# A change to a kernel

A Trainium2 kernel in raw Bass. Each change is traced through the code before it is run; then its result is given, and at the end why.

## The inputs

From the reference program:

~~~python
kernel_name = 'mk_flamingo_gated_d1_seqx_r4_c4e83a'
~~~

The reference program's inputs, by name, type and shape:

~~~text
x: float32 [8, 512, 256]
ctx_1024: float32 [8, 512, 256]
g_xattn: float32 [1]
g_ffn: float32 [1]
L0_xattn_Wq: float32 [256, 256]
L0_xattn_Wk: float32 [256, 256]
L0_xattn_Wv: float32 [256, 256]
L0_xattn_Wo: float32 [256, 256]
L0_ffn_Wg: float32 [256, 8]
L0_ffn_bg: float32 [8]
L0_ffn_W1: float32 [8, 256, 256]
L0_ffn_b1: float32 [8, 256]
L0_ffn_W2: float32 [8, 256, 256]
L0_ffn_b2: float32 [8, 256]
~~~

## The kernel

This version passes the check below.

~~~python
from contextlib import ExitStack
import concourse.bass as bass
from concourse import mybir
ALU = mybir.AluOpType
ACT = mybir.ActivationFunctionType
AX = mybir.AxisListType
F32 = mybir.dt.float32
BF16 = mybir.dt.bfloat16
I32 = mybir.dt.int32
U32 = mybir.dt.uint32
P = 128
D = 256
KC = D // P
H = 16
EPS = 1e-5
GB = 4
T8 = 8
T_DVE = 2
E = 8
DE = D + E
RING = 8
ROW = D + 4
C_ID, C_TRI, C_MASK, C_REV, C_BASE, C_TRI8 = 0, P, 2 * P, 2 * P + 8, 2 * P + 16, 2 * P + 24
C_TOK = C_TRI8 + 64
C_NUM = C_TOK + 32
C_BLK = C_NUM + E * 32
C_END = C_BLK + 4
def wait(eng, sem, value):
    if isinstance(value, int) and value <= 0:
        return
    eng.wait_ge(sem, value)
def wait_apart(eng, sem, value, passed):
    if isinstance(value, int) and value <= 0:
        return
    eng.wait_ge(sem, value)
    eng.sem_inc(passed, 1)
class Steps:
    def __init__(self, eng, sem, call, per_call):
        self.eng, self.sem, self.base, self.per, self.at = eng, sem, call * per_call, per_call, 0
    def then(self, ins, passed=None):
        ins.then_inc(self.sem, 1)
        self.at += 1
        assert self.at <= self.per
        if passed is None:
            self.eng.wait_ge(self.sem, self.base + self.at)
        else:
            wait_apart(self.eng, self.sem, self.base + self.at, passed)
def flamingo_block(nc, x, x_t, ctx_t, g_x, g_f, w_kv, w_qg, w_o, wo_t, bg, w1b, w2, b2, consts, out):
    tokens = x.shape[0]
    tiles = tokens // P
    pairs = tiles // 2
    region = P + tokens
    blocks = tiles + E - 1
    x_v = x.rearrange("(p j) d -> p j d", p=P)
    rows = nc.dram_tensor("routed_rows", (E * region, ROW), F32).ap()
    with ExitStack() as stack:
        def sb(name, shape, dt=F32):
            return stack.enter_context(nc.sbuf_tensor("sb_" + name, shape, dt))
        def ps(name, shape):
            return stack.enter_context(nc.psum_tensor("ps_" + name, shape, F32))
        def sem(name):
            return stack.enter_context(nc.semaphore(name))
        cst = sb("cst", [P, C_END])
        wkv = sb("wkv", [P, 2, KC, D])
        wqg = sb("wqg", [P, KC, DE])
        wqg_c = sb("wqg_c", [P, KC, DE])
        wo_sb = sb("wo", [P, KC, D])
        wog = sb("wog", [P, KC, DE])
        mean_w = sb("mean_w", [P, P])
        bg_sb = sb("bg", [P, E])
        w2_sb = sb("w2", [P, E, KC, D])
        b2_sb = sb("b2", [P, E, D])
        gates = sb("gates", [P, 2])
        tg = sb("tg", [P, 2])
        gelu_0 = sb("gelu_0", [P, 2])
        tri = sb("tri", [P, P], BF16)
        ones = sb("ones", [P, P], BF16)
        neg_half = sb("neg_half", [P, 2])
        x_sb = sb("x", [P, tiles, D])
        ct = sb("ct", [P, KC, 2, P])
        st = sb("st", [P, 2, 6])
        mv = sb("mv", [P, 2, 2])
        ve = sb("ve", [P, 2])
        rstd = sb("rstd", [P, 2])
        xt = sb("xt", [P, KC, 2, P])
        q_n = sb("q_n", [P, 2, D])
        xg = sb("xg", [P, pairs, 2, E])
        y_q = sb("y_q", [P, 32, H])
        y_k = sb("y_k", [P, 32, H])
        y_v = sb("y_v", [P, 32, H])
        qt = sb("qt", [P, 32, H])
        kt = sb("kt", [P, 32, H])
        vt = sb("vt", [P, 32, H])
        kb = sb("kb", [P, 32, T8, H])
        vb = sb("vb", [P, 32, T8, H])
        mx = sb("mx", [P, 2, 32])
        pe_x = sb("pe_x", [P, 2, 512])
        sm = sb("sm", [P, 2, 32])
        rs = sb("rs", [P, 2, 32])
        rt = sb("rt", [P, 2, 32])
        at = sb("at", [P, 2, GB, 4, H])
        om = sb("om", [P, 2, H, 32])
        cn = sb("cn", [P, 2, H, H])
        ot = sb("ot", [P, KC, 2, P])
        xs = [sb(f"xs_{i}", [P, 2, ROW]) for i in range(2)]
        st1 = sb("st1", [P, 2, 6])
        ve1 = sb("ve1", [P, 2])
        lg = sb("lg", [P, 2, E])
        lm = sb("lm", [P, 2])
        le = sb("le", [P, 2, E])
        lw = sb("lw", [P, 2])
        oh = sb("oh", [P, 2, E])
        oh_b = sb("oh_b", [P, 2, E], BF16)
        base = sb("base", [P, E])
        rb = sb("rb", [P, 2, E])
        tot = sb("tot", [P, 2, E])
        pos = sb("pos", [P, 2])
        pos_i = sb("pos_i", [P, 2], U32)
        pad_row = sb("pad_row", [P, ROW])
        nbm = sb("nbm", [P, E, 32])
        nb = sb("nb", [P, E])
        cmm = sb("cmm", [P, E, E])
        cum = sb("cum", [P, 2, E])
        org = sb("org", [P, E])
        fin = sb("fin", [P, E])
        past = sb("past", [P, 2, E])
        mine = sb("mine", [P, 2, E])
        at_row = sb("at_row", [P, 2, E])
        slack = sb("slack", [P, E])
        lap = sb("lap", [P, 2])
        lap_d = sb("lap_d", [P, 2, 32], BF16)
        skip = sb("skip", [P, 64])
        tab_f = sb("tab_f", [P, 2, 2, 32])
        tab_t = sb("tab_t", [P, 2, 64])
        tab = sb("tab", [P, 2, 64], I32)
        w1_sb = [sb(f"w1_{i}", [P, KC * D + KC]) for i in range(RING)]
        xb = [sb(f"xb_{i}", [P, ROW]) for i in range(RING)]
        xbn = [sb(f"xbn_{i}", [P, D]) for i in range(2)]
        xbt = [sb(f"xbt_{i}", [P, KC, P]) for i in range(2)]
        ht = [sb(f"ht_{i}", [P, KC, P]) for i in range(2)]
        yo = [sb(f"yo_{i}", [P, D]) for i in range(2)]
        yf = [sb(f"yf_{i}", [P, D]) for i in range(2)]
        tok_i = [sb(f"tok_i_{i}", [P, 1], U32) for i in range(2)]
        tr = [ps(f"tr{i}", [P, 512]) for i in range(2)]
        pr = ps("pr", [P, 1024])
        so = ps("so", [P, 1024])
        qg = ps("qg", [P, 1024])
        rank_ps = qg[:, DE:DE + 4 * E]
        cst_in, gate_in, late_in = sem("cst_in"), sem("gate_in"), sem("late_in")
        wk_in, wv_in, wq_in, wo_in = sem("wk_in"), sem("wv_in"), sem("wq_in"), sem("wo_in")
        x_in, xt_in, ct_in = sem("x_in"), sem("xt_in"), sem("ct_in")
        setup_step, consts_ok, zero_ok = sem("setup_step"), sem("consts_ok"), sem("zero_ok")
        tanh_ok, mean_done, wqg_ok = sem("tanh_ok"), sem("mean_done"), sem("wqg_ok")
        wog_done, wog_ok = sem("wog_done"), sem("wog_ok")
        passed_dve, passed_pool = sem("passed_dve"), sem("passed_pool")
        ln_step, ln_var, ln_pow, qn_done = sem("ln_step"), sem("ln_var"), sem("ln_pow"), sem("qn_done")
        q_done, k_done, v_done = sem("q_done"), sem("k_done"), sem("v_done")
        yq_out, yk_out, yv_out = sem("yq_out"), sem("yk_out"), sem("yv_out")
        qt_done, kt_done, vt_done = sem("qt_done"), sem("kt_done"), sem("vt_done")
        qt_out, kt_out, vt_out = sem("qt_out"), sem("kt_out"), sem("vt_out")
        kb_done, vb_done = sem("kb_done"), sem("vb_done")
        score_done = sem("score_done")
        max_done, sub_done, exp_done = sem("max_done"), sem("sub_done"), sem("exp_done")
        at_done, at_out = sem("at_done"), sem("at_out")
        sum_done, inv_done, rt_done = sem("sum_done"), sem("inv_done"), sem("rt_done")
        av_done = sem("av_done")
        om_done = sem("om_done")
        cn_done, ot_done, ot_out, wo_done = sem("cn_done"), sem("ot_done"), sem("ot_out"), sem("wo_done")
        res_step, res_var, res_pow = sem("res_step"), sem("res_var"), sem("res_pow")
        pick_step, oh_done, rank_done = sem("pick_step"), sem("oh_done"), sem("rank_done")
        pos_step, rank_read, pos_done = sem("pos_step"), sem("rank_read"), sem("pos_done")
        routed = sem("routed")
        pad_in = sem("pad_in")
        tab_step, tab_done = sem("tab_step"), sem("tab_done")
        lap_done, lap_spread = sem("lap_done"), sem("lap_spread")
        xb_in = [sem(f"xb_in{i}") for i in range(RING)]
        w1_in = [sem(f"w1_in{i}") for i in range(RING)]
        xbn_done, xbt_done, xbt_out = sem("xbn_done"), sem("xbt_done"), sem("xbt_out")
        h_done, gelu_done = sem("h_done"), sem("gelu_done")
        y_done, yb_done, yf_done = sem("y_done"), sem("yb_done"), sem("yf_done")
        stored = [sem(f"stored{i}") for i in range(2)]
        ident = cst[:, C_ID:C_ID + P]
        block = stack.enter_context(nc.Block())
        def slots(eng, pre, slot):
            pre()
            slot(0, 0)
            slot(1, 1)
            with eng.Fori(1, pairs // 2 - 1) as turn:
                slot(2 * turn, 0)
                slot(2 * turn + 1, 1)
            for k in range(pairs - 2, pairs + 2):
                slot(k, k % 2)
        def has(k, shift):
            return not isinstance(k, int) or 0 <= k + shift < pairs
        def block_slots(eng, slot, skew):
            for b in range(RING):
                slot(b, b, 0)
            with eng.Fori(1, blocks // RING) as turn:
                for q in range(RING):
                    slot(RING * turn + q, q, turn)
            for b in range(blocks - blocks % RING, blocks + skew):
                slot(b, b % RING, b // RING)
        def divide(eng, n, s):
            if s == 0:
                eng.wait_ge(rt_done, n + 1)
                wait(eng, ot_done, n)
            ins = eng.tensor_tensor(cn[:, s], om[:, s, :, 0:H],
                                    rt[:, s, 0:H].unsqueeze(1).broadcast_to([P, H, H]), ALU.mult)
            if s == 1:
                ins.then_inc(cn_done, 1)
        def fetch_w1(eng, b, q):
            ex = eng.value_load(tab[0:1, 1, bass.ds(b, 1)], min_val=0, max_val=E - 1)
            wait(eng, gelu_done, b - RING + 1)
            eng.dma_start(w1_sb[q][:], w1b[bass.ds(ex, 1)].rearrange("a p f -> p (a f)")).then_inc(w1_in[q], 16)
        @block.sync
        def _(sp):
            def load_x(n):
                sp.wait_ge(x_in, 16 * n)
                sp.dma_start(x_sb[:, bass.ds(2 * n, 2), :], x_v[:, bass.ds(2 * n, 2), :]).then_inc(x_in, 16)
            def load(n):
                if has(n, 1):
                    load_x(n + 1)
                sp.wait_ge(v_done, n)
                sp.dma_start(ct[:].rearrange("p a b c -> p (a b c)"),
                             ctx_t[bass.ds(n, 1)].rearrange("a p f -> p (a f)")).then_inc(ct_in, 16)
                sp.wait_ge(q_done, n)
                sp.dma_start(xt[:].rearrange("p a b c -> p (a b c)"),
                             x_t[bass.ds(n, 1)].rearrange("a p f -> p (a f)")).then_inc(xt_in, 16)
            sp.dma_start(ct[:].rearrange("p a b c -> p (a b c)"), ctx_t[0]).then_inc(ct_in, 16)
            sp.dma_start(wkv[:, 0], w_kv[:, 0]).then_inc(wk_in, 16)
            sp.dma_start(wkv[:, 1], w_kv[:, 1]).then_inc(wv_in, 16)
            sp.dma_start(wqg[:], w_qg).then_inc(wq_in, 16)
            sp.dma_start(cst[:], consts).then_inc(cst_in, 16)
            sp.dma_start(x_sb[:, 0:2, :], x_v[:, 0:2, :]).then_inc(x_in, 16)
            sp.dma_start(xt[:].rearrange("p a b c -> p (a b c)"), x_t[0]).then_inc(xt_in, 16)
            sp.dma_start(gates[:, 0:1], g_x.partition_broadcast(P)).then_inc(gate_in, 16)
            sp.dma_start(gates[:, 1:2], g_f.partition_broadcast(P)).then_inc(gate_in, 16)
            sp.dma_start(bg_sb[:], bg.partition_broadcast(P)).then_inc(gate_in, 16)
            sp.dma_start(wo_sb[:], w_o).then_inc(wo_in, 16)
            sp.dma_start(wog[:, :, 0:D], wo_t).then_inc(wo_in, 16)
            load_x(1)
            load(1)
            load(2)
            sp.wait_ge(consts_ok, 1)
            sp.dma_start(rows.rearrange("(e r) w -> r e w", e=E)[0:P],
                         pad_row[:].unsqueeze(1).broadcast_to([P, E, ROW])).then_inc(pad_in, 16)
            sp.dma_start(w2_sb[:], w2).then_inc(late_in, 16)
            sp.dma_start(b2_sb[:].rearrange("p e d -> p (e d)"), b2.partition_broadcast(P)).then_inc(late_in, 16)
            with sp.Fori(3, pairs - 1) as n:
                load(n)
            load(pairs - 1)
            sp.wait_ge(tab_done, 1)
            sp.wait_ge(routed, 32 * pairs)
            sp.wait_ge(pad_in, 16)
            def fetch(b, q, turn):
                row = sp.value_load(tab[0:1, 0, bass.ds(b, 1)], min_val=0, max_val=(E - 1) * region + tokens)
                wait(sp, yf_done, b - RING + 1)
                sp.dma_start(xb[q][:], rows[bass.ds(row, P), :]).then_inc(xb_in[q], 16)
                if not isinstance(b, int) or b >= RING:
                    fetch_w1(sp, b, q)
            block_slots(sp, fetch, 0)
            for i in range(2):
                sp.wait_ge(stored[i], 16 * ((blocks + 1 - i) // 2))
        @block.tensor
        def _(pe):
            def project(src, w, dst, width, done):
                for s in range(2):
                    for kc in range(KC):
                        last = pe.matmul(dst[:, s * 512:s * 512 + width] if width > D else dst[:, s * D:(s + 1) * D],
                                         lhsT=src[:, kc, s, :], rhs=w[:, kc, :],
                                         start=(kc == 0), stop=(kc == KC - 1))
                    if done is wo_done:
                        last.then_inc(done, 1)
                if done is not wo_done:
                    last.then_inc(done, 1)
            def pr_read(n, out_sem):
                if isinstance(n, int) and n < 3:
                    wait(pe, out_sem, n)
                else:
                    pe.wait_ge(res_step, 4 * (n - 3) + 2)
            def project_k(n):
                pe.wait_ge(ct_in, 16 * (n + 1))
                pr_read(n, yk_out)
                project(ct, wkv[:, 0], pr[:, 512:1024], D, k_done)
            def project_v(n):
                pr_read(n, yv_out)
                project(ct, wkv[:, 1], pr[:, 0:512], D, v_done)
            def project_q(n):
                pe.wait_ge(xt_in, 16 * (n + 1))
                wait(pe, qn_done, n)
                wait(pe, yq_out, n)
                wait(pe, rank_read, n - 2)
                project(xt, wqg_c, qg, DE, q_done)
            def transpose_y(y, bank, done):
                for g in range(GB):
                    last = pe.transpose(tr[bank][:, g * P:(g + 1) * P],
                                        y[:, T8 * g:T8 * (g + 1), :].rearrange("p t h -> p (t h)"), ident)
                last.then_inc(done, 1)
            def transpose_k(n):
                pe.wait_ge(yk_out, n + 1)
                wait(pe, qt_out, n)
                transpose_y(y_k, 0, kt_done)
            def transpose_v(n):
                pe.wait_ge(yv_out, n + 1)
                wait(pe, vt_out, n)
                wait(pe, ot_out, n - 1)
                transpose_y(y_v, 1, vt_done)
            def transpose_q(n):
                pe.wait_ge(yq_out, n + 1)
                pe.wait_ge(kt_out, n + 1)
                wait(pe, at_out, 2 * n - 1)
                transpose_y(y_q, 0, qt_done)
            def scores(n):
                pe.wait_ge(qt_out, n + 1)
                pe.wait_ge(kb_done, 2 * n + 2)
                if isinstance(n, int) and n == 0:
                    pe.wait_ge(zero_ok, 1)
                for s in range(2):
                    wait(pe, om_done, 2 * n - 1 + s if not isinstance(n, int) or n > 0 else 0)
                    for g in range(GB):
                        for c in range(4):
                            i = (g * 4 + c) * 2 + s
                            q = s * 512 + g * P
                            last = pe.matmul(so[32 * c:32 * c + H, q:q + P], lhsT=qt[:, i, :],
                                             rhs=kb[:, i, :, :].rearrange("p t j -> p (t j)"),
                                             start=True, stop=True)
                    last.then_inc(score_done, 1)
            def transpose_a(n, s, more):
                pe.wait_ge(exp_done, 2 * n + s + 1)
                if more:
                    pe.wait_ge((kt_out, vt_out)[s], n + 2)
                elif s == 1:
                    pe.wait_ge(ot_out, n)
                for g in range(GB):
                    last = pe.transpose(tr[s][:, g * P:(g + 1) * P],
                                        pe_x[:, s, g * P:(g + 1) * P], ident)
                last.then_inc(at_done, 1)
            def values(n, s):
                pe.wait_ge(vb_done, n + 1)
                pe.wait_ge(at_out, 2 * n + s + 1)
                for g in range(GB):
                    for c in range(4):
                        i = (g * 4 + c) * 2 + s
                        q = s * 512 + g * P
                        last = pe.matmul(so[32 * c:32 * c + H, q:q + P], lhsT=at[:, s, g, c, :],
                                         rhs=vb[:, i, :, :].rearrange("p t h -> p (t h)"),
                                         start=True, stop=True)
                last.then_inc(av_done, 1)
            def transpose_o(n):
                pe.wait_ge(cn_done, n + 1)
                for kc in range(KC):
                    for s in range(2):
                        q = (kc * 2 + s) * P
                        last = pe.transpose(tr[1][:, q:q + P],
                                            cn[:, s, 8 * kc:8 * kc + 8, :].rearrange("p h i -> p (h i)"), ident)
                last.then_inc(ot_done, 1)
            def project_o(n, more):
                pe.wait_ge(ot_out, n + 1)
                if more:
                    pe.wait_ge(yv_out, n + 3)
                    pe.wait_ge(yk_out, n + 3)
                project(ot, wog, pr, DE, wo_done)
            def ranks(n):
                pe.wait_ge(oh_done, n + 1)
                rhs = oh_b[:].rearrange("p s e -> p (s e)")
                pe.matmul(rank_ps[:, 0:2 * E], lhsT=tri[:], rhs=rhs, start=True, stop=True)
                pe.matmul(rank_ps[:, 2 * E:4 * E], lhsT=ones[:], rhs=rhs, start=True, stop=True).then_inc(rank_done, 1)
            def slot(k, q):
                more = has(k, 1)
                first = isinstance(k, int) and k == 0
                if isinstance(k, int) and k == 1:
                    pe.wait_ge(consts_ok, 1)
                if more and not first:
                    project_k(k + 1)
                if has(k, 0):
                    scores(k)
                if has(k, -1):
                    transpose_o(k - 1)
                if has(k, -2):
                    ranks(k - 2)
                if isinstance(k, int) and k == 0:
                    pe.wait_ge(wog_ok, 1)
                if more:
                    project_v(k + 1)
                    transpose_k(k + 1)
                    project_q(k + 1)
                    transpose_v(k + 1)
                if has(k, 0) and not more:
                    transpose_a(k, 0, more)
                if has(k, -1):
                    project_o(k - 1, more)
                if has(k, 0):
                    if more:
                        transpose_a(k, 0, more)
                    transpose_a(k, 1, more)
                if more:
                    transpose_q(k + 1)
                if has(k, 0):
                    values(k, 0)
                    values(k, 1)
            def pre():
                pe.wait_ge(wk_in, 16)
                project_k(0)
                pe.wait_ge(wq_in, 16)
                pe.wait_ge(zero_ok, 1)
                for kc in range(KC):
                    last = pe.matmul(qg[:, 0:DE], lhsT=mean_w[:], rhs=wqg[:, kc, :], start=(kc == 0), stop=(kc == KC - 1))
                last.then_inc(mean_done, 1)
                pe.wait_ge(wv_in, 16)
                project_v(0)
                pe.wait_ge(cst_in, 16)
                transpose_k(0)
                pe.wait_ge(wqg_ok, 1)
                project_q(0)
                transpose_v(0)
                pe.wait_ge(wo_in, 32)
                for hc in range(KC):
                    for kc in range(KC):
                        last = pe.matmul(pr[:, hc * E:(hc + 1) * E], lhsT=wo_sb[:, kc, hc * P:(hc + 1) * P],
                                         rhs=wqg_c[:, kc, D:DE], start=(kc == 0), stop=(kc == KC - 1))
                last.then_inc(wog_done, 1)
                project_k(1)
                transpose_q(0)
            slots(pe, pre, slot)
            def transpose_b(b, i):
                pe.wait_ge(xbn_done, b + 1)
                wait(pe, xbt_out, b - 1)
                for kc in range(KC):
                    last = pe.transpose(tr[i][:, kc * P:(kc + 1) * P], xbn[i][:, kc * P:(kc + 1) * P], ident)
                last.then_inc(xbt_done, 1)
            def layer1(b, q, turn):
                i = q % 2
                pe.wait_ge(xbt_out, b + 1)
                pe.wait_ge(w1_in[q], 16 * (turn + 1))
                wait(pe, gelu_done, b - 1)
                for ic in range(KC):
                    for kc in range(KC):
                        last = pe.matmul(pr[:, 512 * i + ic * P:512 * i + (ic + 1) * P],
                                         lhsT=w1_sb[q][:, kc * D + ic * P:kc * D + (ic + 1) * P],
                                         rhs=xbt[i][:, kc, :], start=(kc == 0), stop=(kc == KC - 1))
                last.then_inc(h_done, 1)
            def layer2(b, i):
                ex = pe.value_load(tab[0:1, 1, bass.ds(b, 1)], min_val=0, max_val=E - 1)
                pe.wait_ge(gelu_done, b + 1)
                wait(pe, yb_done, b - 1)
                for ic in range(KC):
                    last = pe.matmul(so[:, 512 * i:512 * i + D], lhsT=ht[i][:, ic, :],
                                     rhs=w2_sb[:, bass.ds(ex, 1), ic, :].rearrange("p a d -> p (a d)"),
                                     start=(ic == 0), stop=(ic == KC - 1))
                last.then_inc(y_done, 1)
            pe.wait_ge(late_in, 32)
            pe.wait_ge(tab_done, 1)
            pe.wait_ge(lap_done, 1)
            pe.matmul(qg[:, 0:64], lhsT=ones[:], rhs=lap_d[:].rearrange("p a b -> p (a b)"),
                      start=True, stop=True).then_inc(lap_spread, 1)
            transpose_b(0, 0)
            def expert_slot(b, q, turn):
                i = q % 2
                known = isinstance(b, int)
                if not known or b < blocks:
                    layer1(b, q, turn)
                if known and b == 0:
                    transpose_b(1, 1)
                else:
                    layer2(b - 1, 1 - i)
                if not known or b + 2 < blocks:
                    transpose_b(b + 2, i)
            block_slots(pe, expert_slot, 1)
        @block.scalar
        def _(act):
            def scale_q(n):
                act.wait_ge(q_done, n + 1)
                act.wait_ge(ln_pow, n + 1)
                wait(act, yq_out, n)
                for s in range(2):
                    last = act.activation(q_n[:, s, :], qg[:, 512 * s:512 * s + D], ACT.Copy, scale=rstd[:, s:s + 1])
                last.then_inc(qn_done, 1)
            def copy_qt(n):
                act.wait_ge(qt_done, n + 1)
                wait(act, score_done, 2 * n)
                act.copy(qt[:].rearrange("p a b -> p (a b)"), tr[0][:]).then_inc(qt_out, 1)
            def copy_kt(n):
                act.wait_ge(kt_done, n + 1)
                wait(act, kb_done, 2 * n)
                act.copy(kt[:].rearrange("p a b -> p (a b)"), tr[0][:]).then_inc(kt_out, 1)
            def copy_vt(n):
                act.wait_ge(vt_done, n + 1)
                wait(act, vb_done, n)
                act.copy(vt[:].rearrange("p a b -> p (a b)"), tr[1][:]).then_inc(vt_out, 1)
            def spread(dst, src, first, end):
                for t in range(first, end):
                    last = act.activation(dst[:, :, t, :], src[:], ACT.Copy, scale=cst[:, C_MASK + t:C_MASK + t + 1])
                return last
            def spread_k(n, first, end):
                if first == T_DVE:
                    wait(act, score_done, 2 * n)
                    act.wait_ge(kt_out, n + 1)
                last = spread(kb, kt, first, end)
                if end == T8:
                    last.then_inc(kb_done, 1)
            def spread_v(n, first, end):
                if first == 0:
                    wait(act, av_done, 2 * n)
                    act.wait_ge(vt_out, n + 1)
                last = spread(vb, vt, first, end)
                if end == T8:
                    last.then_inc(vb_done, 1)
            def exps(n, s):
                act.wait_ge(sub_done, 2 * n + s + 1)
                act.activation(pe_x[:, s, :], pe_x[:, s, :], ACT.Exp, scale=float(H) ** -0.5).then_inc(exp_done, 1)
            def copy_at(n, s):
                act.wait_ge(at_done, 2 * n + s + 1)
                wait(act, av_done, 2 * n)
                act.copy(at[:, s].rearrange("p g c i -> p (g c) i"),
                         tr[s][:].rearrange("p (q w) -> p q w", w=32)[:, :, 0:H]).then_inc(at_out, 1)
            def copy_ot(n):
                act.wait_ge(ot_done, n + 1)
                wait(act, wo_done, 2 * n)
                act.copy(ot[:].rearrange("p a b c -> p (a b c)"), tr[1][:]).then_inc(ot_out, 1)
            def slot(k, q):
                more = has(k, 1)
                if isinstance(k, int) and k == pairs - 1:
                    spread_v(k, 0, 5)
                    exps(k, 0)
                    copy_ot(k - 1)
                    exps(k, 1)
                    copy_at(k, 0)
                    spread_v(k, 5, 6)
                    copy_at(k, 1)
                    spread_v(k, 6, T8)
                    return
                if has(k, 0):
                    spread_v(k, 0, T8)
                    exps(k, 0)
                if has(k, -1):
                    copy_ot(k - 1)
                if has(k, 0):
                    exps(k, 1)
                if more:
                    copy_kt(k + 1)
                    spread_k(k + 1, T_DVE, 4)
                    scale_q(k + 1)
                    copy_vt(k + 1)
                    spread_k(k + 1, 4, 5)
                if has(k, 0):
                    copy_at(k, 0)
                    copy_at(k, 1)
                if more:
                    spread_k(k + 1, 5, 6)
                    copy_qt(k + 1)
                    spread_k(k + 1, 6, T8)
            def pre():
                copy_kt(0)
                spread_k(0, T_DVE, 5)
                scale_q(0)
                spread_k(0, 5, T8)
                copy_vt(0)
                copy_qt(0)
                act.wait_ge(gate_in, 48)
                act.activation(tg[:], gates[:], ACT.Tanh).then_inc(tanh_ok, 1)
            slots(act, pre, slot)
            def expert_slot(b, q, turn):
                i = q % 2
                known = isinstance(b, int)
                if not known or b < blocks:
                    act.wait_ge(h_done, b + 1)
                    wait(act, y_done, b - 1)
                    for ic in range(KC):
                        last = act.activation(ht[i][:, ic, :], pr[:, 512 * i + ic * P:512 * i + (ic + 1) * P], ACT.Gelu,
                                              bias=w1_sb[q][:, KC * D + ic:KC * D + ic + 1])
                    last.then_inc(gelu_done, 1)
                if known and b == 0:
                    copy_xbt(1, 1)
                if not known or b + 2 < blocks:
                    copy_xbt(b + 2, i)
                if known and b + 3 < RING:
                    fetch_w1(act, b + 3, b + 3)
            def copy_xbt(b, i):
                act.wait_ge(xbt_done, b + 1)
                wait(act, h_done, b - 1)
                act.copy(xbt[i][:].rearrange("p a b -> p (a b)"), tr[i][:, 0:KC * P]).then_inc(xbt_out, 1)
            act.activation(gelu_0[:], tg[:], ACT.Gelu)
            act.wait_ge(tab_done, 1)
            for b in range(3):
                fetch_w1(act, b, b)
            copy_xbt(0, 0)
            block_slots(act, expert_slot, 0)
        @block.vector
        def _(dve):
            def stats_x_1(n):
                dve.wait_ge(x_in, 16 * (n + 1))
                for s in range(2):
                    last = dve.bn_stats(st[:, s, :], x_sb[:, bass.ds(2 * n + s, 1), :].rearrange("p a d -> p (a d)"))
                last.then_inc(ln_step, 1)
            def stats_x_2(n):
                wait_apart(dve, ln_step, 2 * n + 1, passed_dve)
                for s in range(2):
                    last = dve.bn_aggr(mv[:, s, :], st[:, s, :])
                last.then_inc(ln_step, 1)
            def stats_x_3(n):
                dve.wait_ge(ln_step, 2 * n + 2)
                wait(dve, ln_pow, n)
                dve.tensor_scalar(ve[:], mv[:, :, 1], EPS, None, ALU.add).then_inc(ln_var, 1)
            def turn_k(n):
                dve.wait_ge(k_done, n + 1)
                wait(dve, kt_done, n)
                dve.transpose(y_k[:].rearrange("p t h -> p h t"),
                              pr[:, 512:1024].rearrange("p (s h i) -> p h s i", s=2, h=H)).then_inc(yk_out, 1)
            def turn_v(n):
                dve.wait_ge(v_done, n + 1)
                wait(dve, vt_done, n)
                dve.transpose(y_v[:].rearrange("p t j -> p j t"),
                              pr[:, 0:512].rearrange("p (s h j) -> p j s h", s=2, h=H)).then_inc(yv_out, 1)
            def turn_q(n):
                dve.wait_ge(qn_done, n + 1)
                dve.tensor_copy(xg[:, bass.ds(n, 1)].rearrange("p a s e -> p (a s) e"),
                                qg[:].rearrange("p (s c) -> p s c", s=2)[:, :, D:DE])
                wait(dve, qt_done, n)
                dve.transpose(y_q[:].rearrange("p t h -> p h t"),
                              q_n[:].rearrange("p s (h i) -> p h s i", h=H)).then_inc(yq_out, 1)
            def spread_k(n):
                dve.wait_ge(kt_out, n + 1)
                wait(dve, score_done, 2 * n)
                for t in range(T_DVE):
                    last = dve.tensor_scalar(kb[:, :, t, :], kt[:], cst[:, C_MASK + t:C_MASK + t + 1], None, ALU.mult)
                last.then_inc(kb_done, 1)
            def scores_of(s):
                return so[:, 512 * s:512 * (s + 1)].rearrange("p (t j) -> p t j", j=H)
            def largest(n, s):
                dve.wait_ge(score_done, 2 * n + s + 1)
                dve.tensor_reduce(mx[:, s, :], scores_of(s), AX.X, ALU.max).then_inc(max_done, 1)
            def shift(n, s):
                wait(dve, at_done, 2 * n)
                dve.wait_ge(max_done, 2 * n + s + 1)
                dve.tensor_tensor(pe_x[:, s, :].rearrange("p (t j) -> p t j", j=H), scores_of(s),
                                  mx[:, s, :].unsqueeze(2).broadcast_to([P, 32, H]), ALU.subtract).then_inc(sub_done, 1)
            def sums(n, s):
                dve.wait_ge(exp_done, 2 * n + s + 1)
                dve.tensor_reduce(sm[:, s, :], pe_x[:, s, :].rearrange("p (t j) -> p t j", j=H), AX.X, ALU.add).then_inc(sum_done, 1)
            def invert(n):
                dve.wait_ge(sum_done, 2 * n + 2)
                wait(dve, rt_done, n)
                dve.reciprocal(rs[:], sm[:]).then_inc(inv_done, 1)
            def turn_inverse(n):
                dve.wait_ge(inv_done, n + 1)
                wait(dve, cn_done, n)
                dve.transpose(rt[:].rearrange("p s t -> p (s t)"), rs[:].rearrange("p s t -> p (s t)")).then_inc(rt_done, 1)
            def turn_o(n, s):
                wait(dve, cn_done, n)
                dve.wait_ge(av_done, 2 * n + s + 1)
                dve.transpose(om[:, s], so[:, 512 * s:512 * (s + 1)].rearrange("p (t h) -> p h t", h=H)).then_inc(om_done, 1)
            def residual(n, xs):
                step = Steps(dve, res_step, n, 4)
                wait(dve, routed, 32 * n - 32)
                for s in range(2):
                    dve.wait_ge(wo_done, 2 * n + s + 1)
                    dve.scalar_tensor_tensor(xs[:, s, 0:D], pr[:, 512 * s:512 * s + D], tg[:, 0:1],
                                             x_sb[:, bass.ds(2 * n + s, 1), :].rearrange("p a d -> p (a d)"), ALU.mult, ALU.add)
                    step.then(dve.scalar_tensor_tensor(lg[:, s, :], pr[:, 512 * s + D:512 * s + DE], tg[:, 0:1],
                                                       xg[:, bass.ds(n, 1), s, :].rearrange("p a e -> p (a e)"), ALU.mult, ALU.add))
                    last = dve.bn_stats(st1[:, s, :], xs[:, s, 0:D])
                step.then(last, passed_dve)
                for s in range(2):
                    last = dve.bn_aggr(xs[:, s, D:D + 2], st1[:, s, :])
                step.then(last)
                dve.tensor_scalar(ve1[:], xs[:, :, D + 1], EPS, None, ALU.add).then_inc(res_var, 1)
                dve.tensor_copy(xs[:, :, D + 2], cst[:, bass.ds(C_TOK + 2 * n, 2)])
            def wide(ap):
                return ap.unsqueeze(1).broadcast_to([P, 2, E])
            def deep(ap):
                return ap.unsqueeze(2).broadcast_to([P, 2, E])
            def pick_1(n, xs):
                dve.wait_ge(res_pow, n + 1)
                for s in range(2):
                    last = dve.scalar_tensor_tensor(lg[:, s, :], lg[:, s, :], xs[:, s, D + 1:D + 2],
                                                    bg_sb[:], ALU.mult, ALU.add)
                last.then_inc(pick_step, 1)
            def pick_2(n):
                dve.wait_ge(pick_step, 4 * n + 1)
                dve.tensor_reduce(lm[:], lg[:], AX.X, ALU.max).then_inc(pick_step, 1)
            def pick_3(n):
                dve.wait_ge(pick_step, 4 * n + 2)
                for s in range(2):
                    last = dve.scalar_tensor_tensor(le[:, s, :], lg[:, s, :], lm[:, s:s + 1], cst[:, C_REV:C_REV + E],
                                                    ALU.is_equal, ALU.mult)
                last.then_inc(pick_step, 1)
            def pick_4(n):
                dve.wait_ge(pick_step, 4 * n + 3)
                dve.tensor_reduce(lw[:], le[:], AX.X, ALU.max).then_inc(pick_step, 1)
            def pick_5(n):
                dve.wait_ge(pick_step, 4 * n + 4)
                wait(dve, rank_done, n)
                dve.tensor_tensor(oh[:], le[:], deep(lw[:]), ALU.is_equal)
                dve.tensor_tensor(oh_b[:], le[:], deep(lw[:]), ALU.is_equal).then_inc(oh_done, 1)
            def read_ranks(n):
                dve.wait_ge(rank_done, n + 1)
                dve.tensor_copy(tot[:].rearrange("p s e -> p (s e)"), rank_ps[:, 2 * E:4 * E])
                dve.tensor_tensor(rb[:], rank_ps[:, 0:2 * E].rearrange("p (s e) -> p s e", s=2), wide(base[:]),
                                  ALU.add).then_inc(rank_read, 1)
            def place_1(n):
                dve.wait_ge(rank_read, n + 1)
                dve.tensor_tensor(rb[:, 1, :], rb[:, 1, :], tot[:, 0, :], ALU.add)
                dve.tensor_tensor(base[:], base[:], tot[:, 0, :], ALU.add).then_inc(pos_step, 1)
            def place_2(n):
                dve.wait_ge(pos_step, 3 * n + 1)
                dve.tensor_tensor(rb[:], rb[:], oh[:], ALU.mult)
                dve.tensor_tensor(base[:], base[:], tot[:, 1, :], ALU.add).then_inc(pos_step, 1)
            def place_3(n):
                dve.wait_ge(pos_step, 3 * n + 2)
                dve.tensor_reduce(pos[:], rb[:], AX.X, ALU.add).then_inc(pos_step, 1)
            def place_4(n):
                dve.wait_ge(pos_step, 3 * n + 3)
                wait(dve, routed, 32 * n)
                dve.tensor_copy(pos_i[:], pos[:]).then_inc(pos_done, 1)
            def slot(k, q):
                if has(k, 1):
                    stats_x_1(k + 1)
                if has(k, -2):
                    pick_4(k - 2)
                if has(k, 0):
                    largest(k, 0)
                if has(k, -2):
                    pick_5(k - 2)
                if has(k, 1):
                    stats_x_2(k + 1)
                if has(k, 0):
                    shift(k, 0)
                    largest(k, 1)
                if has(k, 1):
                    stats_x_3(k + 1)
                    turn_k(k + 1)
                if has(k, 0):
                    shift(k, 1)
                if has(k, -2):
                    read_ranks(k - 2)
                    place_1(k - 2)
                    place_2(k - 2)
                if has(k, 0):
                    sums(k, 0)
                if has(k, -2) and has(k, -1):
                    place_3(k - 2)
                if has(k, 1):
                    turn_v(k + 1)
                if has(k, -2) and has(k, -1):
                    place_4(k - 2)
                if has(k, 0):
                    sums(k, 1)
                    invert(k)
                if has(k, 1):
                    turn_q(k + 1)
                if has(k, 0):
                    turn_inverse(k)
                if has(k, 1):
                    spread_k(k + 1)
                if has(k, -1):
                    residual(k - 1, xs[1 - q])
                if has(k, 0):
                    turn_o(k, 0)
                if has(k, -1):
                    pick_1(k - 1, xs[1 - q])
                if has(k, 0):
                    turn_o(k, 1)
                if isinstance(k, int) and k == pairs - 1:
                    dve.wait_ge(om_done, 2 * pairs)
                    divide(dve, k, 0)
                    divide(dve, k, 1)
                if has(k, -1):
                    pick_2(k - 1)
                    pick_3(k - 1)
            def pre():
                step = Steps(dve, setup_step, 0, 3)
                dve.memset(neg_half[:], -0.5)
                dve.memset(ones[:], 1.0)
                dve.memset(mean_w[:], 1.0 / D)
                for i in range(2):
                    dve.memset(xs[i][:], 0.0)
                dve.memset(tab_f[:], 0.0)
                dve.memset(pad_row[:], 0.0)
                step.then(dve.memset(so[:], 0.0))
                dve.memset(pad_row[:, D + 2:D + 3], 2.0 * tokens)
                dve.sem_inc(zero_ok, 1)
                turn_k(0)
                dve.wait_ge(wq_in, 16)
                dve.wait_ge(mean_done, 1)
                dve.tensor_tensor(wqg_c[:], wqg[:], qg[:, 0:DE].unsqueeze(1).broadcast_to([P, KC, DE]),
                                  ALU.subtract).then_inc(wqg_ok, 1)
                stats_x_1(0)
                stats_x_2(0)
                stats_x_3(0)
                turn_v(0)
                dve.wait_ge(cst_in, 16)
                spread_k(0)
                turn_q(0)
                dve.tensor_copy(tri[:], cst[:, C_TRI:C_TRI + P])
                step.then(dve.tensor_copy(base[:], cst[:, C_BASE:C_BASE + E]))
                dve.sem_inc(consts_ok, 1)
                dve.wait_ge(wo_in, 32)
                dve.wait_ge(wog_done, 1)
                dve.tensor_copy(wog[:, :, D:DE], pr[:, 0:KC * E].rearrange("p (c e) -> p c e", c=KC)).then_inc(wog_ok, 1)
                dve.wait_ge(gate_in, 48)
                dve.wait_ge(tanh_ok, 1)
            slots(dve, pre, slot)
            dve.wait_ge(pos_step, 3 * pairs - 1)
            step = Steps(dve, tab_step, 0, 15)
            step.then(dve.tensor_tensor(nbm[:], base[:].unsqueeze(2).broadcast_to([P, E, 32]),
                                        cst[:, C_NUM:C_NUM + E * 32].rearrange("p (e m) -> p e m", e=E), ALU.is_gt))
            place_3(pairs - 1)
            step.then(dve.tensor_reduce(nb[:], nbm[:], AX.X, ALU.add))
            place_4(pairs - 1)
            dve.scalar_tensor_tensor(org[:], nb[:], float(P), cst[:, C_BASE:C_BASE + E], ALU.mult, ALU.add)
            step.then(dve.tensor_tensor(cmm[:], nb[:].unsqueeze(1).broadcast_to([P, E, E]),
                                        cst[:, C_TRI8:C_TRI8 + 64].rearrange("p (a b) -> p a b", a=E), ALU.mult))
            step.then(dve.tensor_reduce(cum[:, 0, :], cmm[:], AX.X, ALU.add))
            dve.tensor_scalar(fin[:], base[:], -float(P), None, ALU.add)
            def block_number(half, times_p):
                at_c = C_BLK + 2 * half + times_p
                return cst[:, at_c:at_c + 1]
            for half in range(2):
                dve.tensor_scalar(past[:, half], cum[:, 0, :], block_number(half, 0), None, ALU.is_le)
            dve.scalar_tensor_tensor(org[:], cum[:, 0, :], -float(P), org[:], ALU.mult, ALU.add)
            step.then(dve.tensor_tensor(cum[:, 1, :], cum[:, 0, :], nb[:], ALU.subtract))
            dve.tensor_tensor(slack[:], org[:], fin[:], ALU.subtract)
            dve.tensor_reduce(tab_f[:, 1, :, 0], past[:], AX.X, ALU.add)
            for half in range(2):
                dve.scalar_tensor_tensor(at_row[:, half], org[:], block_number(half, 1), fin[:], ALU.add, ALU.min)
                last = dve.scalar_tensor_tensor(mine[:, half], cum[:, 1, :], block_number(half, 0), past[:, half],
                                                ALU.is_le, ALU.subtract)
            step.then(last)
            step.then(dve.tensor_tensor(at_row[:], at_row[:], mine[:], ALU.mult))
            dve.tensor_reduce(tab_f[:, 0, :, 0], at_row[:], AX.X, ALU.add)
            step.then(dve.tensor_scalar(tab_f[:, 1, :, 0], tab_f[:, 1, :, 0], float(E - 1), None, ALU.min))
            step.then(dve.transpose(tab_t[:].rearrange("p a b -> p (a b)"), tab_f[:].rearrange("p a h b -> p (a h b)")))
            step.then(dve.tensor_copy(tab[:], tab_t[:]))
            dve.sem_inc(tab_done, 1)
            for half in range(2):
                last = dve.scalar_tensor_tensor(past[:, half], slack[:], block_number(half, 1), mine[:, half],
                                                ALU.add, ALU.mult)
            step.then(last)
            step.then(dve.tensor_reduce(lap[:], past[:], AX.X, ALU.add))
            for half in range(2):
                last = dve.tensor_scalar(lap_d[:, half], cst[:, C_ID:C_ID + 32], lap[:, half:half + 1], None, ALU.mult)
            last.then_inc(lap_done, 1)
            dve.wait_ge(lap_spread, 1)
            step.then(dve.tensor_scalar(skip[:], qg[:, 0:64], block_number(0, 0), 2.0 * tokens, ALU.is_gt, ALU.mult))
            def norm_b(b, q, turn):
                i = q % 2
                dve.wait_ge(xb_in[q], 16 * (turn + 1))
                wait(dve, xbt_done, b - 1)
                dve.tensor_scalar(xbn[i][:], xb[q][:, 0:D], xb[q][:, D:D + 1], xb[q][:, D + 1:D + 2],
                                  ALU.subtract, ALU.mult).then_inc(xbn_done, 1)
            def finish(b, q, nth):
                i = q % 2
                ex = dve.value_load(tab[0:1, 1, bass.ds(b, 1)], min_val=0, max_val=E - 1)
                dve.wait_ge(y_done, b + 1)
                wait(dve, stored[i], 16 * nth)
                dve.tensor_tensor(yo[i][:], so[:, 512 * i:512 * i + D],
                                  b2_sb[:, bass.ds(ex, 1), :].rearrange("p a d -> p (a d)"), ALU.add).then_inc(yb_done, 1)
                dve.tensor_tensor(tok_i[i][:], xb[q][:, D + 2:D + 3], skip[:, bass.ds(b, 1)], ALU.add)
                dve.wait_ge(yb_done, b + 1)
                dve.scalar_tensor_tensor(yf[i][:], yo[i][:], tg[:, 1:2], xb[q][:, 0:D], ALU.mult, ALU.add).then_inc(yf_done, 1)
            dve.wait_ge(late_in, 32)
            for b in range(3):
                norm_b(b, b, 0)
            def expert_slot(b, q, turn):
                known = isinstance(b, int)
                if not known or b + 3 < blocks:
                    norm_b(b + 3, (q + 3) % RING, turn + (q + 3) // RING)
                if not known or b > 0:
                    finish(b - 1, (q - 1) % RING, RING // 2 * turn + (q - 1) // 2)
            block_slots(dve, expert_slot, 1)
        @block.gpsimd
        def _(pool):
            def pow_x(n):
                pool.wait_ge(ln_var, n + 1)
                wait(pool, qn_done, n)
                pool.tensor_tensor(rstd[:], ve[:], neg_half[:], ALU.pow).then_inc(ln_pow, 1)
            def pow_x1(n, xs):
                pool.wait_ge(res_var, n + 1)
                pool.tensor_tensor(xs[:, :, D + 1], ve1[:], neg_half[:], ALU.pow).then_inc(res_pow, 1)
            def route(n, xs):
                pool.wait_ge(pos_done, n + 1)
                wait_apart(pool, res_pow, n + 1, passed_pool)
                for s in range(2):
                    pool.indirect_dma_start(rows, bass.IndirectOffsetOnAxis(ap=pos_i[:, s:s + 1], axis=0),
                                            xs[:, s, :], None).then_inc(routed, 16)
            def slot(k, q):
                if has(k, -1) and has(k, 0):
                    pool.wait_ge(om_done, 2 * k)
                    divide(pool, k - 1, 0)
                    divide(pool, k - 1, 1)
                if has(k, 1):
                    pow_x(k + 1)
                if has(k, -2):
                    route(k - 2, xs[q])
                if has(k, -1):
                    pow_x1(k - 1, xs[1 - q])
            def pre():
                pool.wait_ge(zero_ok, 1)
                pow_x(0)
            slots(pool, pre, slot)
            def store(b, q, turn):
                i = q % 2
                wait_apart(pool, yf_done, b + 1, passed_pool)
                pool.indirect_dma_start(out, bass.IndirectOffsetOnAxis(ap=tok_i[i][:, 0:1], axis=0),
                                        yf[i][:], None, bounds_check=tokens - 1, oob_is_err=False).then_inc(stored[i], 16)
            block_slots(pool, store, 0)
def kernel(x, ctx_1024, g_xattn, g_ffn, L0_xattn_Wq, L0_xattn_Wk, L0_xattn_Wv, L0_xattn_Wo, L0_ffn_Wg,
           L0_ffn_bg, L0_ffn_W1, L0_ffn_b1, L0_ffn_W2, L0_ffn_b2):
    import concourse.bacc as bacc
    import numpy as np
    from concourse.bass_utils import run_bass_kernel_spmd
    a = {k: np.asarray(v) for k, v in locals().items() if k in (
        "x", "ctx_1024", "g_xattn", "g_ffn", "L0_xattn_Wq", "L0_xattn_Wk", "L0_xattn_Wv", "L0_xattn_Wo",
        "L0_ffn_Wg", "L0_ffn_bg", "L0_ffn_W1", "L0_ffn_b1", "L0_ffn_W2", "L0_ffn_b2")}
    shape = a["x"].shape
    tokens = shape[0] * shape[1]
    tiles = tokens // P
    pairs = tiles // 2
    region = P + tokens
    def chunked(w):
        return np.moveaxis(w.reshape(w.shape[:-2] + (KC, P, w.shape[-1])), -3, -2)
    ctx_t = a["ctx_1024"].reshape(P, pairs, 2, KC, P).transpose(1, 4, 3, 2, 0).reshape(pairs, P, KC * 2 * P)
    x_t = a["x"].reshape(P, pairs, 2, KC, P).transpose(1, 4, 3, 2, 0).reshape(pairs, P, KC * 2 * P)
    w_kv = np.stack([chunked(a[f"L0_xattn_W{n}"].T) for n in "kv"], axis=1)
    w_qg = chunked(np.concatenate([a["L0_xattn_Wq"].T, a["L0_ffn_Wg"]], axis=1))
    w1 = chunked(a["L0_ffn_W1"]).reshape(E, P, KC * D)
    b1 = a["L0_ffn_b1"].reshape(E, KC, P).transpose(0, 2, 1)
    w1b = np.concatenate([w1, b1], axis=2)
    w2 = chunked(a["L0_ffn_W2"]).transpose(1, 0, 2, 3)
    p = np.arange(P)
    consts = np.zeros((P, C_END), np.float32)
    consts[:, C_ID:C_ID + P] = np.eye(P)
    consts[:, C_TRI:C_TRI + P] = p[:, None] < p[None, :]
    consts[:, C_MASK:C_MASK + T8] = (p[:, None] // H) == np.arange(T8)[None, :]
    consts[:, C_REV:C_REV + E] = E - np.arange(E)
    consts[:, C_BASE:C_BASE + E] = region * np.arange(E) + P
    consts[:, C_TRI8:C_TRI8 + E * E] = (np.arange(E)[None, :] <= np.arange(E)[:, None]).reshape(-1)
    consts[:, C_TOK:C_TOK + tiles] = tiles * p[:, None] + np.arange(tiles)[None, :]
    consts[:, C_NUM:C_NUM + E * 32] = (region * np.arange(E)[:, None] + P + P * np.arange(32)[None, :]).reshape(-1)
    consts[:, C_BLK:C_BLK + 4] = np.stack([p, P * p, p + 32, P * (p + 32)], axis=1)
    ins = {
        "x_in": a["x"].reshape(tokens, D), "xt_in_": x_t, "ctx_in": ctx_t, "gx_in": a["g_xattn"], "gf_in": a["g_ffn"],
        "wkv_in": w_kv, "wqg_in": w_qg, "wo_in_": chunked(a["L0_xattn_Wo"]),
        "wot_in": chunked(a["L0_xattn_Wo"].T), "bg_in": a["L0_ffn_bg"], "w1_in_": w1b,
        "w2_in": w2, "b2_in": a["L0_ffn_b2"].reshape(-1), "consts_in": consts,
    }
    ins = {k: np.ascontiguousarray(v) for k, v in ins.items()}
    nc = bacc.Bacc("TRN2", target_bir_lowering=False, num_devices=1)
    aps = [nc.dram_tensor(k, v.shape, mybir.dt.from_np(v.dtype), kind="ExternalInput").ap() for k, v in ins.items()]
    out = nc.dram_tensor("out_rows", (tokens, D), F32, kind="ExternalOutput").ap()
    flamingo_block(nc, *aps, out)
    r = run_bass_kernel_spmd(nc, [ins], core_ids=[0])
    return r.results[0]["out_rows"].reshape(shape)
~~~

## The check

Each version is built for the chip and then run in the instruction-level simulator with its race detector on. The run must end, and the outputs must be finite and agree with the reference within bounds. A version can fail by a data race, a semaphore race, a deadlock, NaN or inf, wrong values, a read of memory that it has not written, or a refusal by the build. The simulator fills memory that was never written with NaN and refuses most reads of bytes that still belong to an earlier tile.

## Change 1, to the kernel above

~~~diff
--- before.py
+++ after.py
@@ -212,6 +212,8 @@
             ex = eng.value_load(tab[0:1, 1, bass.ds(b, 1)], min_val=0, max_val=E - 1)
             wait(eng, gelu_done, b - RING + 1)
             eng.dma_start(w1_sb[q][:], w1b[bass.ds(ex, 1)].rearrange("a p f -> p (a f)")).then_inc(w1_in[q], 16)
+        def act_fetches(b, q):
+            return q % 2 == 1 or (isinstance(b, int) and b < RING)
         @block.sync
         def _(sp):
             def load_x(n):
@@ -256,7 +258,7 @@
                 row = sp.value_load(tab[0:1, 0, bass.ds(b, 1)], min_val=0, max_val=(E - 1) * region + tokens)
                 wait(sp, yf_done, b - RING + 1)
                 sp.dma_start(xb[q][:], rows[bass.ds(row, P), :]).then_inc(xb_in[q], 16)
-                if not isinstance(b, int) or b >= RING:
+                if not act_fetches(b, q):
                     fetch_w1(sp, b, q)
             block_slots(sp, fetch, 0)
             for i in range(2):
@@ -454,14 +456,13 @@
             pe.matmul(qg[:, 0:64], lhsT=ones[:], rhs=lap_d[:].rearrange("p a b -> p (a b)"),
                       start=True, stop=True).then_inc(lap_spread, 1)
             transpose_b(0, 0)
+            transpose_b(1, 1)
             def expert_slot(b, q, turn):
                 i = q % 2
                 known = isinstance(b, int)
                 if not known or b < blocks:
                     layer1(b, q, turn)
-                if known and b == 0:
-                    transpose_b(1, 1)
-                else:
+                if not known or b > 0:
                     layer2(b - 1, 1 - i)
                 if not known or b + 2 < blocks:
                     transpose_b(b + 2, i)
@@ -569,12 +570,11 @@
                         last = act.activation(ht[i][:, ic, :], pr[:, 512 * i + ic * P:512 * i + (ic + 1) * P], ACT.Gelu,
                                               bias=w1_sb[q][:, KC * D + ic:KC * D + ic + 1])
                     last.then_inc(gelu_done, 1)
-                if known and b == 0:
-                    copy_xbt(1, 1)
                 if not known or b + 2 < blocks:
                     copy_xbt(b + 2, i)
-                if known and b + 3 < RING:
-                    fetch_w1(act, b + 3, b + 3)
+                ahead = 3 if known and b < RING - 3 else 5
+                if (not known or b + ahead < blocks) and act_fetches(b + ahead, (q + ahead) % RING):
+                    fetch_w1(act, b + ahead, (q + ahead) % RING)
             def copy_xbt(b, i):
                 act.wait_ge(xbt_done, b + 1)
                 wait(act, h_done, b - 1)
@@ -584,6 +584,7 @@
             for b in range(3):
                 fetch_w1(act, b, b)
             copy_xbt(0, 0)
+            copy_xbt(1, 1)
             block_slots(act, expert_slot, 0)
         @block.vector
         def _(dve):
~~~

### Trace

1. Hunks in order.
- `act_fetches(b, q)`: new predicate, true for odd q, or for an integer `b < RING`.
- SP `fetch`: the guard on `fetch_w1(sp, b, q)` becomes `not act_fetches(b, q)`. It touches `w1_sb[q]`, `w1_in[q]`, `gelu_done`.
- PE: `transpose_b(1, 1)` moves ahead of the slots. It touches `tr[1]`, `xbn[1]`, `xbt_done`. The branch around `layer2` becomes `b > 0`.
- ACT `expert_slot`: `copy_xbt(1, 1)` leaves slot 0, and the fetch distance becomes `ahead` = 3 or 5. It touches `w1_sb`, `w1_in`, `tab`, `gelu_done`.
- ACT: `copy_xbt(1, 1)` is put after `copy_xbt(0, 0)`. It touches `xbt[1]`, `tr[1]`, `xbt_out`.

2. Loop sizes. `C_NUM = C_TOK + 32` gives up to 32 token columns. With tiles = 32, pairs = 16 and `blocks = tiles + E - 1` = 39. `block_slots` issues integer b = 0..7, then `Fori(1, 4)` for b = 8..31, then integer b = 32..38 plus the skew. For any tile count the pair loops allow (`slot(0, 0)`, `slot(1, 1)` and then four tail slots), blocks is at least 10, so block 9 exists in any case.

3. Early transpose on PE. `transpose_b(1, 1)` waits `xbn_done` >= 2, and `wait(pe, xbt_out, 0)` is dropped. Does it overwrite a live `tr[1]`? The last pair phase wrote `tr[1]` in `transpose_o(15)`, and ACT read it in `copy_ot(15)`. `project_o` waits `pe.wait_ge(ot_out, n + 1)` = 16 before PE goes on. The earlier readers, `copy_at(15, 1)`, are covered by `pe.wait_ge(at_out, 2 * n + s + 1)` in `values`. So the bank is free.

4. Does that move make a cycle? `xbn_done` >= 2 needs `norm_b(0)` and `norm_b(1)` on DVE. DVE first passes `dve.wait_ge(lap_spread, 1)`, whose matmul PE issues before `transpose_b(0, 0)`. `norm_b(1)` waits `xbt_done` >= 0, which is dropped. No dependence leads back to PE, so no cycle here. `norm_b(2)` rewrites `xbn[0]` and waits `xbt_done` >= 1, which comes from `transpose_b(0, 0)`. Closed.

5. The moved `copy_xbt(1, 1)`. It waits `xbt_done` >= 2, and `wait(act, h_done, 0)` is dropped. `xbt[1]` has no earlier reader. Then in slot 0 PE runs `layer1(0)` on `xbt_out` >= 1, and `transpose_b(2, 0)` on `xbt_out` >= 1, which is the copy of block 0 out of `tr[0]`. `copy_xbt(2, 0)` waits `h_done` >= 1. Increments of `xbt_out` still come in block order, all from ACT. The new order holds.

6. SP side of the weight fetch. For b = 0..7 `act_fetches` is true by its second term, so SP fetches nothing. In the loop b is symbolic and only `q % 2 == 1` counts: SP fetches q = 0, 2, 4, 6, thus blocks 8, 10, 12, and so on. Blocks 9, 11, 13 and every later odd block depend on ACT. In the tail b = 32..38 the same parity rule holds.

7. ACT side, by hand. Before the slots, `for b in range(3)` fetches blocks 0, 1, 2. The line is `ahead = 3 if known and b < RING - 3 else 5`, with `RING - 3` = 5.
- b = 0: 3. b = 1: 4. b = 2: 5. b = 3: 6. b = 4: ahead 3, block 7. All pass the second term of `act_fetches`.
- b = 5: ahead 5, block 10, q = 2. Even and not below RING, so no fetch.
- b = 6: block 11, q = 3, fetched.
- b = 7: block 12, q = 4, no fetch.
- turn 1, q = 0, b = 8: block 13, q = 5, fetched. b = 10: block 15. b = 12: block 17, q = 1.

Who fetches block 9? It needs b = 4 with ahead 5, or b = 6 with ahead 3. Slot 4 used 3 and slot 6 used 5. SP skips q = 1. No line fetches block 9.

8. Does the missing fetch stop the run, or does a later one fill the count? `layer1` in turn 1, q = 1 has `pe.wait_ge(w1_in[q], 16 * (turn + 1))`, so `w1_in[1]` >= 32. Block 1 gave 16. The next increment on `w1_in[1]` comes from block 17, which ACT issues in slot b = 12, after that slot's activations. ACT reaches slot 12 only through slot 9, where `act.wait_ge(h_done, b + 1)` asks `h_done` >= 10. `h_done` reaches 10 only with `layer1(9)` on PE, which stands on `w1_in[1]`. Both are program-order waits on their own queues, so PE and ACT hold each other.

9. Could any other engine release it? `w1_in[1]` is incremented only inside `fetch_w1`, called by SP for even q and by ACT. DVE's `finish(9)` waits `y_done` >= 10, which PE does not give. Pool's `store` waits `yf_done`, and SP's `fetch` stops at `wait(sp, yf_done, b - RING + 1)`. Everything comes to rest.

10. Remaining places before that point. Fetch of block 11 at b = 6: `wait(eng, gelu_done, 4)`, an ACT wait on its own earlier completions; met, since slot 6 follows the gelu of block 6. It guards `w1_sb[3]`, whose last readers are PE's `layer1(3)`, ended before `h_done` 4, and the gelu bias of block 3, both behind `gelu_done` 4. Block 13 asks `gelu_done` >= 6, likewise met. For even q, block 0 was loaded by ACT and block 8 by SP; SP waits `gelu_done` >= 1, which follows PE's wait on `w1_in[0]` >= 16, so the two increments are ordered. The Trainium skill's DMA page warns that two DMAs in flight on one semaphore can satisfy a count early; here each ring slot has its own semaphore, with one DMA at a time.

11. Operand legality. `value_load(tab[0:1, 1, bass.ds(b + 5, 1)])` reaches column 31 + 5 = 36 inside the loop, under 64, and below 39 blocks. `tab` is written before `tab_done`, which ACT waits. In the tail, `b + ahead < blocks` bounds the fetches. Nothing to refuse is visible.

12. Weighing. The moved transpose and copy keep their orders, and the even fetches stay ordered. The switch of `ahead` from 3 to 5 between slots 4 and 5 leaves block 9 fetched by neither queue, and PE's wait for 32 on `w1_in[1]` cannot be met on any schedule. No earlier race was found. The forecast is a hang at block 9, in turn 1 of the expert loop.

Verdict before the run: it deadlocks (chance of passing: 3 in 100).

### Result

The version deadlocked.

~~~text
DeadlockException: Deadlock detected!
simulate(): machine quiescent with 5 timeline(s) still parked — deadlock:
  Core 0: PE waits for ACT, ACT waits for PE.
  The program has branches, so an instruction said to be still to come may never run.
  Core 0: PE is stuck at I-1882 (EventSemaphore, just before kernel.py:440): w1_in1 (Sem177) is 16 and must be >= 32. ACT I-3066 (DMACopy, kernel.py:214) would add 16, but comes 35 instructions after I-2990, where ACT is stuck.
  Core 0: ACT is stuck at I-2990 (EventSemaphore, just before kernel.py:570): h_done (Sem187) is 9 and must be >= 10. PE I-1838 (Matmult, kernel.py:440) adds 1 on each pass of its loop, and PE is stuck in that loop at I-1882; 14 more instructions would add to it.
  Core 0: DVE is stuck at I-4262 (RegisterAlu, just before kernel.py:857): y_done (Sem189) is 8 and must be >= 9. PE I-1871 (Matmult, kernel.py:449) adds 1 on each pass of its loop, and PE is stuck in that loop at I-1882; 15 more instructions would add to it.
  Core 0: SP is stuck at I-5000 (FusedRegOps, just before kernel.py:260): yf_done (Sem191) is 8 and must be >= 9. DVE I-4237 (TensorScalarPtr, kernel.py:861) adds 1 on each pass of its loop, and DVE is stuck in that loop at I-4262; 15 more instructions would add to it.
  Core 0: PL is stuck at I-4873 (EventSemaphore, just before kernel.py:905): yf_done (Sem191) is 8 and must be >= 9. DVE I-4237 (TensorScalarPtr, kernel.py:861) adds 1 on each pass of its loop, and DVE is stuck in that loop at I-4262; 15 more instructions would add to it.
~~~

## Trying a fix

Step 7 found this fault: slot 4 fetches block 7, slot 6 fetches block 11, and block 9 belongs to neither queue. The message confirms step 8: PE holds `w1_in1` at 16 against 32, and ACT stands at `h_done` 9 against 10, 35 instructions before its next addition.

~~~diff
--- before.py
+++ after.py
@@ -573,5 +573,5 @@
                 if not known or b + 2 < blocks:
                     copy_xbt(b + 2, i)
-                ahead = 3 if known and b < RING - 3 else 5
+                ahead = (3 if b < RING - 3 else 4 if b == RING - 3 else 5) if known else 5
                 if (not known or b + ahead < blocks) and act_fetches(b + ahead, (q + ahead) % RING):
                     fetch_w1(act, b + ahead, (q + ahead) % RING)
~~~

Slot 5 now fetches block 9 instead of discarding even block 10, which stays with SP. Slots 6, 8 and onward to 32 supply odd blocks 11 to 37 once each. The fetch waits `gelu_done` >= 2, behind PE's and ACT's use of `w1_sb[1]`, and behind PE's wait for 16. Block 17 comes after the gelu of block 9. The remaining risk is a fault in the loop or tail that the hang hid; none shows in the counts. Chance of passing: 94 in 100.

The patched version passed the check.

The run confirms that the missing fetch of block 9 was the fault, and that no other stopped the simulator behind it; the patched version was not run on a chip. The patch cures the fault: one fetch is added. The moved transpose and copy, the split by parity and distance 5 from slot 6 on all stay, so only slot 5 looks 4 blocks ahead. No run tested those hunks singly.

## Why change 1 failed

The rule that decides the case comes from the code: each block needs exactly one fetch, and a fetch that ACT issues must stand in its queue before any wait that depends on those weights.

Before the change, ACT took every block below `RING` and SP every later one, without a gap. A chip would hang too: the hang page of the Trainium skill lists unsatisfiable semaphore waits as a cause (not run).

The trace in hindsight. Step 7 decided it by asking "Who fetches block 9?", and step 8 followed the missing fetch to the cycle between PE and ACT.

Step 9 names a wait that DVE never reaches in "DVE's `finish(9)` waits `y_done` >= 10". PE stops in `layer1(9)` ahead of `layer2(8)`, so `y_done` is 8 and DVE stands in `finish(8)`, which needs 9.

Step 11 is false in "reaches column 31 + 5 = 36". ACT's symbolic fetches come only from even b, so the last is b = 30, column 35.

The patched version's pass supports steps 3 to 5 and the distance-5 fetches of step 10 in the simulator, since all of them stay in it.

To carry over. When a change splits a prefetch between two queues or changes its distance partway, list the block fetched in each slot across the switch and check that every block has exactly one fetch, and that no wait ahead of that fetch in its own queue depends on that block's weights.
